# A change to a kernel

A Trainium2 kernel in raw Bass. Each change is traced through the code before it is run; then its result is given, and at the end why.

## The inputs

From the reference program:

~~~python
kernel_name = 'mk_lm_tower_d1_tok_ids768_r4_bd8a55'
~~~

The reference program's inputs, by name, type and shape:

~~~text
x: int32 [16, 128]
itok_BS_0_15: int32 [16, 128]
itok_BS_0_3: int32 [16, 128]
itok_BS_0_9999: int32 [16, 128]
itok_BS_0_2047: int32 [16, 128]
fside_BS_age_tau: float32 [16, 128]
fside_BS_delays_tau: float32 [16, 128]
L0_tok_word_table: float32 [8000, 192]
L0_tok_modalities_table: float32 [16, 192]
L0_tok_seg_table: float32 [4, 192]
L0_tok_npi_table: float32 [2500, 192]
L0_tok_posi_table: float32 [512, 192]
L0_tok_age_w: float32 [1, 191]
L0_tok_age_b: float32 [191]
L0_tok_age_w0: float32 [1, 1]
L0_tok_age_b0: float32 [1]
L0_tok_delay_w: float32 [1, 191]
L0_tok_delay_b: float32 [191]
L0_tok_delay_w0: float32 [1, 1]
L0_tok_delay_b0: float32 [1]
L0_tok_ln_gamma: float32 [192]
L0_tok_ln_beta: float32 [192]
L0_attn_qkv_w: float32 [576, 192]
L0_attn_qkv_b: float32 [576]
L0_attn_proj_w: float32 [192, 192]
L0_attn_proj_b: float32 [192]
L0_attn_q_norm_w: float32 [16]
L0_attn_k_norm_w: float32 [16]
L0_ffn_ln_w: float32 [192]
L0_ffn_w_router: float32 [192, 16]
L0_ffn_wi: float32 [16, 192, 768]
L0_ffn_wo: float32 [16, 768, 192]
~~~

## The kernel

This version passes the check below. Parts that the changes do not touch are left out, as marked.

~~~python
from contextlib import ExitStack
import concourse.bass as bass
from concourse import mybir
F32 = mybir.dt.float32
BF16 = mybir.dt.bfloat16
I32 = mybir.dt.int32
U32 = mybir.dt.uint32
ALU = mybir.AluOpType
ACT = mybir.ActivationFunctionType
AX = mybir.AxisListType.X
P = 128
NSEQ = 16
D = 192
HALF = D // 2
HEADS = 12
HD = D // HEADS
GROUPS = 3
CHUNKS = HEADS // GROUPS
HPAD = 32
NE = 16
CAP = 64
FF = 768
FC = FF // P
SLOTS = NSEQ * CAP
SPLIT = SLOTS // P
NLISTS = NE * SPLIT
WCOL = 2 * FF + FC * D
GW = GROUPS * HPAD
MODAL_V, SEG_V, WORD_V, NPI_V, POS_V = 16, 4, 8000, 2500, 512
T2V = D - 1
NPAIR = NSEQ // 2
NBLK = (NSEQ * P - NE) // P + NE
ROW = 2 * D + 1
BIG = float(1 << 20)
RSQRT_BITS = 1597463007.0
ROUND = 12582912.0
TWO_PI = 6.283185307179586
TWO_PI_HI = 6.28125
TWO_PI_LO = TWO_PI - TWO_PI_HI
PI_BELOW = 3.1415925
LN_EPS, NORM_EPS, RMS_EPS = 1e-12, 1e-5, 1e-6
SHARED = 7048
ARENA_FIRST = 10
def tower_kernel(nc, t, out):
    assert NBLK == 31
    ctx = ExitStack()
    with ctx:
        def sb(name, shape, dt=F32):
            return ctx.enter_context(nc.sbuf_tensor(name, shape, dt))
        sems = {}
        def sem(name):
            if name not in sems:
                sems[name] = ctx.enter_context(nc.semaphore("s_" + name))
            return sems[name]
# ... lines 55 to 57 left out
        def carver(ap, start, end):
            at = [start]
            def carve(cols):
                a = at[0]
                at[0] += cols
                assert at[0] <= end, (at[0], end)
                return ap[:, a:a + cols]
            return carve
# ... lines 66 to 81 left out
        pvT = [arena(HEADS * HPAD), share_a(HEADS * HPAD)]
        nT = oT
        probsT = [share_a(HEADS * P) for _ in range(2)]
        row = [share_a(ROW) for _ in range(2)]
        h1 = [share_a(D) for _ in range(2)]
        x2 = [share_a(D) for _ in range(2)]
        o_sb = [share_a(D) for _ in range(2)]
        wqkv = share_a(2 * 3 * D)[0:HALF + 1, :].rearrange("p (k f) -> p k f", k=2)
        wproj = share_a(2 * D)[0:HALF + 1, :].rearrange("p (k f) -> p k f", k=2)
        hidT = [share_b(FC * P) for _ in range(2)]
        res = [share_b(D) for _ in range(2)]
# ... lines 93 to 98 left out
        guardT = [sb(f"guardT{u}", [HEADS, P], BF16) for u in range(2)]
        wrout = sb("wrout", [HALF, 2, NE])
        vectors = sb("vectors", [P, 7, D])
        t2v_w, t2v_b = vectors[:, 0:2, :], vectors[:, 2:4, :]
# ... lines 103 to 132 left out
        psum = [ctx.enter_context(nc.psum_tensor(f"psum{u}", [P, 4, 512], F32)) for u in range(2)]
        psum_s = [psum[u][:, 0:3, :] for u in range(2)]
        psum_m = [psum[u][:, 3, :] for u in range(2)]
        def cols(tile, start, n):
            return tile[:, start:start + n]
        STATS, MV, RSTD1, MV2, RSTD2, MV3, RSTD3, SSQ, RSTDN = 0, 8, 10, 12, 14, 16, 18, 20, 22
        NMR1, NMR2, NMR3, STATS3, RSUM, TOP, NEGTOP, EXPS, ZSUM, ONEH, SCR = 24, 25, 26, 28, 72, 84, 92, 93, 109, 110, 126
        TOPF, PRIO, BASE, KEEP, DEST, SPLITNO = 144, 145, 146, 147, 148, 149
        pair_dram = nc.dram_tensor("pair_rows", [MODAL_V * SEG_V, D], F32).ap()
        rows = nc.dram_tensor("token_rows", [NSEQ * P, ROW], F32).ap()
        lists = nc.dram_tensor("expert_lists", [P * NLISTS, 1], F32).ap()
        def freed(eng, semaphore, value):
            if not isinstance(value, int) or value > 0:
                eng.wait_ge(semaphore, value)
        def seqs(i):
            return [(u, 2 * i + u) for u in range(2)]
        def phase_b(eng, blocks):
            both = (0, 1)
            blocks(0, 0, both, both)
            blocks(1, 2, both, both)
            with eng.Fori(1, NBLK // 4 - 1) as d:
                blocks(2 * d, 0, both, both)
                blocks(2 * d + 1, 2, both, both)
            blocks(NBLK // 2 - 3, 0, both, both)
            blocks(NBLK // 2 - 2, 2, both, (0,))
            blocks(NBLK // 2 - 1, 0, both, ())
            blocks(NBLK // 2, 2, (0,), ())
        def next_blocks(q):
            if isinstance(q, int) and q >= NBLK // 2 - 1:
                return (0,) if q == NBLK // 2 - 1 else ()
            return (0, 1)
        def further(i):
            return not isinstance(i, int) or i + 3 < NPAIR
        def phase_a(start, eng, back, route):
            start()
            back(0, True, True, False)
            with eng.Fori(1, NPAIR - 3) as i:
                back(i, True, True, True)
            back(NPAIR - 3, True, True, True)
            back(NPAIR - 2, True, False, True)
            back(NPAIR - 1, False, False, True)
            route(NPAIR - 1)
        assert ARENA_FIRST - 4 == NPAIR - 2
        EARLY = 4
        N_CONST = 6
        LG = 0
        block = ctx.enter_context(nc.Block())
        @block.sync
        def _(sp):
            def load(name, dst, src):
                sp.dma_start(dst, src).then_inc(sem(name), 16)
# ... lines 184 to 189 left out
            load("pair_stored", pair_dram, pair_table[:, 0:D])
            load("const", wqkv[0:HALF, 0, :], t["qkv_wT"][0:HALF, :])
            load("const", wqkv[0:HALF + 1, 1, :], t["qkv_wT"][HALF:D + 1, :])
            load("const", wproj[0:HALF, 0, :], t["proj_wT"][0:HALF, :])
            load("const", wproj[0:HALF + 1, 1, :], t["proj_wT"][HALF:D + 1, :])
            load("const", wrout[:, :, :], t["w_router"].rearrange("(k p) f -> p k f", p=HALF))
            load("const", qk_norm[:, :], t["qk_norm"])
            sp.wait_ge(sem("zeroed"), 1)
            load("lists0", lists.rearrange("(p q) o -> p (q o)", p=P), tokens[:, :])
            def load_expert(e):
                sp.dma_start(w_by_expert[0:HALF, e, 0:2 * FF].rearrange("p (k f) -> p k f", k=2),
                             t["wi"][e].rearrange("(k p) f -> p k f", p=HALF)).then_inc(sem("weights"), 16)
                sp.dma_start(w_by_expert[:, e, 2 * FF:WCOL].rearrange("p (k f) -> p k f", k=FC),
                             t["wo"][e].rearrange("(k p) f -> p k f", p=P)).then_inc(sem("weights"), 16)
            def load_expert_at(e):
                at = e * WCOL
                sp.dma_start(weights[0:HALF, bass.ds(at, 2 * FF)].rearrange("p (k f) -> p k f", k=2),
                             t["wi"][bass.ds(e, 1), :, :].rearrange("o (k p) f -> p (o k) f", p=HALF)).then_inc(sem("weights"), 16)
                sp.dma_start(weights[:, bass.ds(at + 2 * FF, FC * D)].rearrange("p (k f) -> p k f", k=FC),
                             t["wo"][bass.ds(e, 1), :, :].rearrange("o (k p) f -> p (o k) f", p=P)).then_inc(sem("weights"), 16)
            def store_and_load(i, experts):
                for u, n in seqs(i):
                    sp.wait_ge(sem("out0"), n + 1)
                    sp.dma_start(out[bass.ds(n * P, P), :], x2[u]).then_inc(sem("out_plain"), 16)
                    sp.dma_start(rows[bass.ds(n * P, P), :], row[u]).then_inc(sem("out_plain"), 16)
                for e in experts:
                    load_expert_at(e)
# ... lines 217 to 237 left out
        def _(pool):
# ... lines 239 to 241 left out
            def arrived(name, value):
                if isinstance(value, int):
                    pool.wait_ge(sem(name), value)
                else:
                    pool.wait_ge(sem(name), turn[name])
                    pool.reg_add(turn[name], turn[name], 1)
# ... lines 248 to 267 left out
            G = nc.gpsimd
            def gather_tables(i, u):
                n = 2 * i + u
                freed(pool, sem("summed"), 2 * i)
                G.tensor_copy(idx4[u][:, :], ids[:, bass.ds(n, 1), :].rearrange("p a k -> p (a k)")).then_inc(sem("idx4"), 1)
                arrived("idx4", n + 1)
                for k, table in enumerate((t["word_table"], t["npi_table"], t["posi_table"], pair_dram)):
                    if k == 3 and isinstance(i, int) and n == 0:
                        pool.wait_ge(sem("pair_stored"), 16)
                    G.indirect_dma_start(
                        out=terms[u][:, k * D:(k + 1) * D], out_offset=None, in_=table,
                        in_offset=bass.IndirectOffsetOnAxis(ap=idx4[u][:, k:k + 1], axis=0),
                    ).then_inc(sem(f"gathered{u}"), 16)
            def power(i, src, made, done):
                for u, n in seqs(i):
                    pool.wait_ge(sem(made), n + 1)
                    G.tensor_tensor(cols(small[u], src[1], 1), cols(small[u], src[0], 1), mhalf[:, :], ALU.pow).then_inc(sem(done), 1)
            def embed(i):
                power(i, (MV + 1, RSTD1), "var1", "rstd1")
            def scale_shift(i):
                for u, n in seqs(i):
                    h = h_all[:, bass.ds(n * D, D)]
                    pool.wait_ge(sem("ident"), 7)
                    pool.wait_ge(sem("ln1a"), n + 1)
                    G.tensor_tensor(h, h, gamma_bc, ALU.mult).then_inc(sem("ln1b"), 1)
                for u, n in seqs(i):
                    h = h_all[:, bass.ds(n * D, D)]
                    pool.wait_ge(sem("ident"), 7)
                    pool.wait_ge(sem("ln1b"), n + 1)
                    G.tensor_tensor(h, h, beta_bc, ALU.add).then_inc(sem("h"), 1)
                power(i, (MV2 + 1, RSTD2), "var2", "rstd2")
            def unrouted(i, u):
                n = 2 * i + u
                arrived("rp", n + 1)
                G.tensor_scalar(x2[u], row[u][:, 0:D], row[u][:, 2 * D:2 * D + 1], None, ALU.mult).then_inc(sem("rp_n"), 1)
                pool.wait_ge(sem("rp_n"), n + 1)
                G.tensor_tensor(x2[u], x2[u], row[u][:, D:2 * D], ALU.add).then_inc(sem("out0"), 1)
            def enlist(i, u):
                arrived("dest", 2 * i + u + 1)
                G.indirect_dma_start(
                    out=lists, out_offset=bass.IndirectOffsetOnAxis(ap=slot_i[u][:, :], axis=0),
                    in_=tok_col[u][:, :], in_offset=None, bounds_check=P * NLISTS - 1, oob_is_err=False,
                ).then_inc(sem("listed"), 16)
            def start():
                for i in range(2):
                    for u in range(2):
                        gather_tables(i, u)
                    embed(i)
                    if i == 0:
                        pool.wait_ge(sem("vectors"), 32)
                    scale_shift(i)
                for u in range(2):
                    gather_tables(2, u)
                pool.wait_ge(sem("lists0"), 16)
            def route(i):
                unrouted(i, 0)
                enlist(i, 0)
                enlist(i, 1)
                unrouted(i, 1)
            def back(i, with_front, with_tok, with_route):
                if with_tok:
                    embed(i + 2)
                if with_route:
                    route(i - 1)
                if with_tok:
                    scale_shift(i + 2)
                if further(i):
                    gather_tables(i + 3, 0)
                power(i, (MV3 + 1, RSTD3), "var3", "rstd3")
                for u, n in seqs(i):
                    pool.wait_ge(sem("x2"), n + 1)
                    G.tensor_tensor(row[u][:, D:2 * D], x2[u], h1[u], ALU.add).then_inc(sem("base"), 1)
                power(i, (SSQ, RSTDN), "ssq_e", "rstdn")
                if further(i):
                    gather_tables(i + 3, 1)
# ... lines 343 to 347 left out
            def gather_rows(q, k0, us):
                for u in us:
                    arrived("gidx", 2 * q + u + 1)
                    G.indirect_dma_start(
                        out=grow[k0 + u], out_offset=None, in_=rows,
                        in_offset=bass.IndirectOffsetOnAxis(ap=gidx[k0 + u][:, :], axis=0),
                    ).then_inc(sem(f"rows{k0 + u}"), 16)
            def blocks(q, k0, us, ahead):
                for u in us:
                    arrived("res", 2 * q + u + 1)
                    G.indirect_dma_start(
                        out=out, out_offset=bass.IndirectOffsetOnAxis(ap=oidx[u][:, :], axis=0),
                        in_=res[u], in_offset=None, bounds_check=NSEQ * P - 1, oob_is_err=False,
                    ).then_inc(sem(f"scattered{u}"), 16)
                gather_rows(q + 2, k0, ahead)
# ... lines 363 to 366 left out
        def _(act):
            S = nc.scalar
            def normalize(dst, src, u, rstd, nmr):
                return S.activation(dst, src, ACT.Identity, scale=cols(small[u], rstd, 1), bias=cols(small[u], nmr, 1))
            def sines(i):
                for u, n in seqs(i):
                    r = turns[u].rearrange("p (k d) -> p k d", k=2)
                    a = terms[u][:, 4 * D:6 * D].rearrange("p (k d) -> p k d", k=2)
                    act.wait_ge(sem("reduced"), n + 1)
                    S.activation(a[:, :, 0:T2V], r[:, :, 0:T2V], ACT.Sin).then_inc(sem("sin"), 1)
            def ln1(i):
                for u, n in seqs(i):
                    h = h_all[:, bass.ds(n * D, D)]
                    act.wait_ge(sem("nmr1"), n + 1)
                    normalize(h, h, u, RSTD1, NMR1).then_inc(sem("ln1a"), 1)
            def attn_in(i):
                for u, n in seqs(i):
                    act.wait_ge(sem("nmr2"), n + 1)
                    freed(act, sem("p_xT"), 2 * i)
                    normalize(xn[u], h_all[:, bass.ds(n * D, D)], u, RSTD2, NMR2).then_inc(sem("xn"), 1)
            def turn_x(i, u):
                act.wait_ge(sem("p_xT"), 2 * i + u + 1)
                S.copy(xT[u][0:HALF, :], psum_s[u][0:HALF, 2, 0:2 * P]).then_inc(sem("xT"), 1)
            def squared(i):
                for u, n in seqs(i):
                    act.wait_ge(sem("p_qkv"), n + 1)
                    freed(act, sem("ssqk0"), 2 * i)
                    S.activation(squares[u], psum_s[u][:, 0, 0:2 * D], ACT.Square).then_inc(sem("sq"), 1)
            def values(i, u):
                n = 2 * i + u
                act.wait_ge(sem("p_qkv"), n + 1)
                freed(act, sem("p_pv"), n - 1 if not isinstance(i, int) or i else 0)
                S.copy(v_aug[u].rearrange("p (h d) -> p h d", d=HPAD)[:, :, 0:HD],
                       psum_s[u][:, 1, 0:D].rearrange("p (h d) -> p h d", d=HD)).then_inc(sem("v"), 1)
            def copy_pv(i, u):
                act.wait_ge(sem("p_pv"), 2 * i + u + 1)
                S.copy(pvT[u], psum_m[u][:, 0:HEADS * HPAD]).then_inc(sem("pvT"), 1)
            def turn_16(i, u):
                n = 2 * i + u
                act.wait_ge(sem("p_kT"), n + 1)
                S.copy(kT16[u][0:GW, :], psum_s[u][0:GW, 2, :]).then_inc(sem("kT16"), 1)
                act.wait_ge(sem("p_qT0"), n + 1)
                S.activation(qT16[u][0:GW, :], psum_s[u][0:GW, 1, :], ACT.Copy, scale=qk_scale[0:GW, 0:1]).then_inc(sem("qT16"), 1)
            def turn_qk(i, u):
                S.copy(kT[u][0:GW, :], psum_s[u][0:GW, 2, :])
                for g in range(GROUPS):
                    r = slice(g * HPAD, (g + 1) * HPAD)
                    last = S.activation(qT[u][r, :].rearrange("p (c g t) -> p c g t", c=CHUNKS, g=GROUPS)[:, :, g, :],
                                        psum_s[u][r, 1, :].rearrange("p (c t) -> p c t", c=CHUNKS), ACT.Copy, scale=qk_scale[r, 0:1])
                last.then_inc(sem("qT"), 1)
            def turn_guard(i, u):
                act.wait_ge(sem("p_guardT"), 2 * i + u + 1)
                S.activation(guardT[u][:, :], psum_m[u][0:HEADS, 2 * P:3 * P], ACT.Copy, scale=-1.0).then_inc(sem("guardT"), 1)
            def turn_n(i):
                for u, n in seqs(i):
                    act.wait_ge(sem("p_nT"), n + 1)
                    S.copy(nT[u][0:HALF, :], psum_m[u][0:HALF, 2 * P:4 * P]).then_inc(sem("nT"), 1)
            def exp_logits(i):
                for u, n in seqs(i):
                    act.wait_ge(sem("negtop"), n + 1)
                    act.wait_ge(sem("topi"), n + 1)
                    S.activation(cols(small[u], EXPS, NE), psum_m[u][:, LG:LG + NE], ACT.Exp,
                                 bias=cols(small[u], NEGTOP, 1), accum_out=cols(small[u], ZSUM, 1)).then_inc(sem("zsum"), 1)
            def exp_scores(i, u):
                act.wait_ge(sem("p_sT"), 2 * i + u + 1)
                S.activation(probsT[u], psum_s[u].rearrange("p b c -> p (b c)"), ACT.Exp).then_inc(sem("probs"), 1)
            def start():
                sines(0)
                ln1(0)
                attn_in(0)
                sines(1)
                turn_x(0, 0)
                turn_x(0, 1)
                ln1(1)
                squared(0)
                values(0, 0)
                values(0, 1)
                act.wait_ge(sem("qk_scale"), 1)
                act.wait_ge(sem("zeros"), 4)
                for u in range(2):
                    turn_16(0, u)
                    turn_qk(0, u)
                turn_guard(0, 0)
                sines(2)
            def route(i):
                turn_n(i)
                exp_logits(i)
            def back(i, with_front, with_tok, with_route):
                turn_guard(i, 1)
                exp_scores(i, 0)
                if with_route:
                    turn_n(i - 1)
                if with_front:
                    attn_in(i + 1)
                exp_scores(i, 1)
                if with_front:
                    turn_x(i + 1, 0)
                    turn_x(i + 1, 1)
                if with_route:
                    exp_logits(i - 1)
                if with_tok:
                    ln1(i + 2)
                if with_front:
                    squared(i + 1)
                copy_pv(i, 0)
                if with_front:
                    values(i + 1, 0)
                copy_pv(i, 1)
                if with_front:
                    values(i + 1, 1)
                    turn_16(i + 1, 0)
                    turn_qk(i + 1, 0)
                for u, n in seqs(i):
                    act.wait_ge(sem("p_oT"), n + 1)
                    S.copy(oT[u][0:HALF, :], psum_m[u][0:HALF, 2 * P:4 * P]).then_inc(sem("oT"), 1)
                if with_front:
                    turn_16(i + 1, 1)
                    turn_qk(i + 1, 1)
                    turn_guard(i + 1, 0)
                for u, n in seqs(i):
                    act.wait_ge(sem("nmr3"), n + 1)
                    freed(act, sem("out_plain"), 64 * i)
                    normalize(x2[u], h1[u], u, RSTD3, NMR3).then_inc(sem("x2"), 1)
                for u, n in seqs(i):
                    act.wait_ge(sem("x2"), n + 1)
                    S.activation(o_sb[u], x2[u], ACT.Square, accum_out=cols(small[u], SSQ + 1, 1)).then_inc(sem("ssq"), 1)
                if further(i):
                    sines(i + 3)
            phase_a(start, act, back, route)
            def turn_rows(q, us, u):
                if u in us:
                    act.wait_ge(sem("b_gT"), 2 * q + u + 1)
                    S.copy(gT[u][0:HALF, :], psum[u][0:HALF, 2, 0:2 * P]).then_inc(sem("gT"), 1)
            def relu(q, u):
                act.wait_ge(sem("b_hid"), 2 * q + u + 1)
                freed(act, sem("b_y"), 2 * q + u - 1 if not isinstance(q, int) or q else 0)
                S.activation(hidT[u], psum[u][:, 0:2, :].rearrange("p b c -> p (b c)")[:, 0:FC * P], ACT.Relu).then_inc(sem("hidT"), 1)
            def blocks(q, k0, us, ahead):
                after = next_blocks(q)
                for u in us:
                    relu(q, u)
                for u in after:
                    turn_rows(q + 1, after, u)
            turn_rows(0, (0, 1), 0)
            turn_rows(0, (0, 1), 1)
            phase_b(act, blocks)
        @block.vector
        def _(dve):
            V = nc.vector
            logit_turn = dve.alloc_register("turn_logit")
            dve.reg_mov(logit_turn, 1)
            for u in range(2):
                for tile in (xT[u], oT[u]):
                    V.memset(tile[HALF:HALF + 1, :], 1.0).then_inc(sem("ones"), 1)
                V.memset(v_aug[u].rearrange("p (h d) -> p h d", d=HPAD)[:, :, HD:HD + 1], 1.0).then_inc(sem("ones"), 1)
                V.memset(v_aug[u].rearrange("p (h d) -> p h d", d=HPAD)[:, :, HD + 1:HPAD], 0.0).then_inc(sem("ones"), 1)
# ... lines 523 to 543 left out
            def reduce_args(i):
                a = [terms[u][:, 4 * D:6 * D].rearrange("p (k d) -> p k d", k=2) for u in range(2)]
                for u, n in seqs(i):
                    freed(dve, sem("summed"), 2 * i)
                    for k in range(2):
                        V.scalar_tensor_tensor(a[u][:, k, :], t2v_w[:, k, :], tau[:, k, bass.ds(n, 1)], t2v_b[:, k, :],
                                               ALU.mult, ALU.add).then_inc(sem("arg"), 1)
                r = [turns[u].rearrange("p (k d) -> p k d", k=2) for u in range(2)]
                for u, n in seqs(i):
                    dve.wait_ge(sem("arg"), 2 * n + 2)
                    freed(dve, sem("sin"), 2 * i)
                    V.tensor_scalar(r[u], a[u], 1.0 / TWO_PI, ROUND, ALU.mult, ALU.add).then_inc(sem("turn0"), 1)
                for u, n in seqs(i):
                    dve.wait_ge(sem("turn0"), n + 1)
                    V.tensor_scalar(r[u], r[u], ROUND, None, ALU.subtract).then_inc(sem("turn1"), 1)
            def reduce_args_on(i):
                a = [terms[u][:, 4 * D:6 * D].rearrange("p (k d) -> p k d", k=2) for u in range(2)]
                r = [turns[u].rearrange("p (k d) -> p k d", k=2) for u in range(2)]
                for u, n in seqs(i):
                    x = a[u][:, :, 0:T2V]
                    dve.wait_ge(sem("turn1"), n + 1)
                    V.scalar_tensor_tensor(x, r[u][:, :, 0:T2V], -TWO_PI_HI, x, ALU.mult, ALU.add).then_inc(sem("turn2"), 1)
                for u, n in seqs(i):
                    x, y = a[u][:, :, 0:T2V], r[u][:, :, 0:T2V]
                    dve.wait_ge(sem("turn2"), n + 1)
                    V.scalar_tensor_tensor(y, y, -TWO_PI_LO, x, ALU.mult, ALU.add).then_inc(sem("turn3"), 1)
                for u, n in seqs(i):
                    y = r[u][:, :, 0:T2V]
                    dve.wait_ge(sem("turn3"), n + 1)
                    V.tensor_scalar(y, y, PI_BELOW, -PI_BELOW, ALU.min, ALU.max).then_inc(sem("reduced"), 1)
# ... lines 574 to 586 left out
            def shift(i, mv_at, rstd_at, nmr_at, tag):
                for u, n in seqs(i):
                    s = small[u]
                    dve.wait_ge(sem("rstd" + tag), n + 1)
                    V.scalar_tensor_tensor(cols(s, nmr_at, 1), cols(s, mv_at, 1), -1.0, cols(s, rstd_at, 1),
                                           ALU.mult, ALU.mult).then_inc(sem("nmr" + tag), 1)
            def h_of(u, n):
                return h_all[:, bass.ds(n * D, D)]
            def sum_terms(i):
                for u, n in seqs(i):
                    dve.wait_ge(sem("sin"), n + 1)
                    dve.wait_ge(sem(f"gathered{u}"), 64 * (i + 1))
                    V.tensor_reduce(h_of(u, n), terms[u].rearrange("p (k d) -> p d k", k=6), AX, ALU.add).then_inc(sem("summed"), 1)
                variance(i, h_of, "summed", "var1", STATS, MV, LN_EPS, "1")
            def second_norm(i):
                variance(i, h_of, "h", "var2", STATS, MV2, NORM_EPS, "2")
                shift(i, MV2, RSTD2, NMR2, "2")
# ... lines 604 to 624 left out
            def guard(i, u):
                dve.wait_ge(sem("p_guard"), 2 * i + u + 1)
                V.tensor_reduce(guard16[u][:, :].rearrange("p (c g) -> p g c", c=CHUNKS),
                                psum_s[u].rearrange("p g (c m) -> p g c m", m=P), AX,
                                ALU.max).then_inc(sem("guard"), 1)
            def attended(i, u):
                n = 2 * i + u
                pv = psum_m[u][:, 0:HEADS * HPAD].rearrange("p (h d) -> p h d", d=HPAD)
                dve.wait_ge(sem("p_pvback"), n + 1)
                freed(dve, sem("ssq"), 2 * i)
                V.reciprocal(cols(small[u], RSUM, HEADS), pv[:, :, HD]).then_inc(sem("rsum"), 1)
                dve.wait_ge(sem("rsum"), n + 1)
                V.tensor_tensor(o_sb[u].rearrange("p (h d) -> p h d", d=HD), pv[:, :, 0:HD],
                                cols(small[u], RSUM, HEADS).unsqueeze(2).broadcast_to([P, HEADS, HD]),
                                ALU.mult).then_inc(sem("o"), 1)
            def residual(i):
                for u, n in seqs(i):
                    dve.wait_ge(sem("p_y"), n + 1)
                    freed(dve, sem("base"), 2 * i)
                    V.tensor_tensor(h1[u], psum_m[u][:, 0:D], h_of(u, n), ALU.add).then_inc(sem("h1"), 1)
                variance(i, lambda u, n: h1[u], "h1", "var3", STATS3, MV3, NORM_EPS, "3")
            def experts_in(i):
                for u, n in seqs(i):
                    s = small[u]
                    dve.wait_ge(sem("ssq"), n + 1)
                    V.tensor_scalar(cols(s, SSQ, 1), cols(s, SSQ + 1, 1), 1.0 / D, RMS_EPS, ALU.mult, ALU.add).then_inc(sem("ssq_e"), 1)
                for u, n in seqs(i):
                    dve.wait_ge(sem("rstdn"), n + 1)
                    freed(dve, sem("out_plain"), 64 * i)
                    V.scalar_tensor_tensor(row[u][:, 0:D], x2[u], cols(small[u], RSTDN, 1), lnw_bc,
                                           ALU.mult, ALU.mult).then_inc(sem("normed"), 1)
            def choose(i):
                for u, n in seqs(i):
                    if isinstance(i, int):
                        dve.wait_ge(sem("p_logit"), n + 1)
                    else:
                        dve.wait_ge(sem("p_logit"), logit_turn)
                        dve.reg_add(logit_turn, logit_turn, 1)
                    V.max(cols(small[u], TOP, 8), psum_m[u][:, LG:LG + NE]).then_inc(sem("top"), 1)
                for u, n in seqs(i):
                    s = small[u]
                    dve.wait_ge(sem("top"), n + 1)
                    V.tensor_scalar(cols(s, NEGTOP, 1), cols(s, TOP, 1), -1.0, None, ALU.mult).then_inc(sem("negtop"), 1)
                    V.max_index(top_i[u][:, :], cols(s, TOP, 8), psum_m[u][:, LG:LG + NE]).then_inc(sem("topi"), 1)
                for u, n in seqs(i):
                    dve.wait_ge(sem("topi"), n + 1)
# ... lines 671 to 677 left out
            def place(i):
                for u, n in seqs(i):
                    s = small[u]
                    dve.wait_ge(sem("zsum"), n + 1)
                    V.reciprocal(row[u][:, 2 * D:2 * D + 1], cols(s, ZSUM, 1)).then_inc(sem("rp"), 1)
                    freed(dve, sem("listed"), 32 * i)
                    V.tensor_copy(tok_col[u][:, :], token_iota[:, bass.ds(n, 1)]).then_inc(sem("tokcol"), 1)
                    dve.wait_ge(sem("p_prio"), n + 1)
                    V.scalar_tensor_tensor(cols(s, SCR, NE), psum_m[u][:, LG + NE:LG + 2 * NE], 1.0, cols(s, ONEH, NE), ALU.mult, ALU.mult,
                                           accum_out=cols(s, PRIO, 1)).then_inc(sem("prio"), 1)
                    dve.wait_ge(sem("total"), n + 1)
                    V.scalar_tensor_tensor(cols(s, EXPS, NE), total[:, :], 1.0, cols(s, ONEH, NE), ALU.mult, ALU.mult,
                                           accum_out=cols(s, BASE, 1)).then_inc(sem("basep"), 1)
                    V.scalar_tensor_tensor(total[:, :], psum_m[u][:, LG + 2 * NE:LG + 3 * NE], float(CAP), total[:, :],
                                           ALU.min, ALU.add).then_inc(sem("total"), 1)
                for u, n in seqs(i):
# ... lines 694 to 704 left out
                    V.scalar_tensor_tensor(cols(s, DEST, 1), cols(s, BASE, 1), float(NLISTS), cols(s, KEEP, 1), ALU.mult, ALU.add).then_inc(sem("dest2"), 1)
                for u, n in seqs(i):
                    s = small[u]
                    dve.wait_ge(sem("dest2"), n + 1)
                    dve.wait_ge(sem("dest1"), n + 1)
                    V.scalar_tensor_tensor(cols(s, DEST, 1), cols(s, SPLITNO, 1), 1.0 - P * NLISTS, cols(s, DEST, 1), ALU.mult, ALU.add).then_inc(sem("dest3"), 1)
                for u, n in seqs(i):
                    s = small[u]
                    dve.wait_ge(sem("dest3"), n + 1)
                    V.scalar_tensor_tensor(cols(s, DEST, 1), cols(s, TOPF, 1), float(SPLIT), cols(s, DEST, 1), ALU.mult, ALU.add).then_inc(sem("dest4"), 1)
                for u, n in seqs(i):
                    dve.wait_ge(sem("dest4"), n + 1)
                    dve.wait_ge(sem("tokcol"), n + 1)
                    V.tensor_scalar(slot_i[u][:, :], cols(small[u], DEST, 1), float(NLISTS), None, ALU.subtract).then_inc(sem("dest"), 1)
            def start():
                reduce_args(0)
                reduce_args_on(0)
                sum_terms(0)
                shift(0, MV, RSTD1, NMR1, "1")
                second_norm(0)
                reduce_args(1)
                reduce_args_on(1)
                sum_terms(1)
                shift(1, MV, RSTD1, NMR1, "1")
                dve.wait_ge(sem("const"), 16 * N_CONST)
                V.scalar_tensor_tensor(qk_scale[:, :], qk_norm[:, 0:1], HD ** -0.5, qk_norm[:, 1:2], ALU.mult, ALU.mult).then_inc(sem("qk_scale"), 1)
                dve.wait_ge(sem("zeros"), 4)
                head_norm(0)
                guard(0, 0)
                guard(0, 1)
                second_norm(1)
                reduce_args(2)
                reduce_args_on(2)
            def route(i):
                choose(i)
                place(i)
            def back(i, with_front, with_tok, with_route):
                if with_tok:
                    sum_terms(i + 2)
                if with_route:
                    choose(i - 1)
                if with_tok:
                    shift(i + 2, MV, RSTD1, NMR1, "1")
                if with_route:
                    place(i - 1)
                if with_front:
                    head_norm(i + 1)
                attended(i, 0)
                if further(i):
                    reduce_args(i + 3)
                attended(i, 1)
                if with_tok:
                    second_norm(i + 2)
                residual(i)
                if with_front:
                    guard(i + 1, 0)
                shift(i, MV3, RSTD3, NMR3, "3")
                if further(i):
                    reduce_args_on(i + 3)
                if with_front:
                    guard(i + 1, 1)
                experts_in(i)
            phase_a(start, dve, back, route)
            steps = [0]
            def planned(ins):
                steps[0] += 1
                ins.then_inc(sem("plan"), 1)
                dve.wait_ge(sem("plan"), steps[0])
            dve.wait_ge(sem("total"), NSEQ + 1)
            big, big2 = (shared[:, 512 * k:512 * k + NBLK * NE].rearrange("p (j e) -> p j e", e=NE) for k in range(2))
            nb, cum, ones = (cols(plan, a, NE) for a in (16, 32, 48))
            nth, ej, before, within, length, late = (cols(plan, 112 + 32 * a, NBLK) for a in range(6))
            over_k = shared[:, 1024:1024 + NE * SPLIT].rearrange("p (e k) -> p e k", k=SPLIT)
            def over(v):
                return v.unsqueeze(1).broadcast_to([P, NBLK, NE])
            planned(V.memset(ones, 1.0))
            planned(V.scalar_tensor_tensor(over_k, total[:, :].unsqueeze(2).broadcast_to([P, NE, SPLIT]), float(P),
                                           list_edge[:, :].unsqueeze(1).broadcast_to([P, NE, SPLIT]), ALU.add, ALU.is_gt))
            planned(V.tensor_reduce(nb, over_k, AX, ALU.add))
            planned(V.tensor_tensor_scan(cum, ones, nb, 0.0, ALU.mult, ALU.add))
            planned(V.tensor_scalar(nth, blk_idx[:, :], 1.0, cum[:, NE - 1:NE], ALU.add, ALU.min))
            planned(V.tensor_tensor(big, over(cum), nth.unsqueeze(2).broadcast_to([P, NBLK, NE]), ALU.is_lt))
            planned(V.tensor_reduce(ej, big, AX, ALU.add))
            planned(V.tensor_scalar(blk_col[:, :], ej, float(WCOL), None, ALU.mult))
            V.tensor_copy(cols(plan, 399, 1), ones[:, 0:1]).then_inc(sem("blk_col"), 1)
            planned(V.tensor_tensor(big2, big, over(nb), ALU.mult))
            planned(V.tensor_reduce(before, big2, AX, ALU.add))
            planned(V.scalar_tensor_tensor(within, nth, 1.0, before, ALU.subtract, ALU.subtract))
            planned(V.scalar_tensor_tensor(blk_list[:, :], ej, float(SPLIT), within, ALU.mult, ALU.add))
            dve.wait_ge(sem("tokens"), 16)
            def pick_rows(q, k0, us):
                for u in us:
                    j = 2 * q + u
                    at = dve.value_load(blk_list[0:1, bass.ds(j, 1)], min_val=0, max_val=NLISTS - 1)
                    if not isinstance(q, int) or q >= 2:
                        dve.wait_ge(sem(f"rows{k0 + u}"), 8 * (q - k0 // 2))
                    V.tensor_copy(gidx[k0 + u][:, :], tokens[:, bass.ds(at, 1)]).then_inc(sem("gidx"), 1)
            def take_wi(q, us):
                for u in us:
                    at = dve.value_load(blk_col[0:1, bass.ds(2 * q + u, 1)], min_val=0, max_val=(NE - 1) * WCOL)
                    freed(dve, sem("b_hid"), 2 * q + u - 1 if not isinstance(q, int) or q else 0)
                    V.tensor_copy(wi_now[u][0:HALF, :], weights[0:HALF, bass.ds(at, 2 * FF)]).then_inc(sem("wi_now"), 1)
            def blocks(q, k0, us, ahead):
                pick_rows(q + 2, k0, ahead)
                take_wi(q + 1, next_blocks(q))
                for u in us:
                    j = 2 * q + u
                    at = dve.value_load(blk_list[0:1, bass.ds(j, 1)], min_val=0, max_val=NLISTS - 1)
                    freed(dve, sem(f"scattered{u}"), 16 * q)
                    V.tensor_tensor(oidx[u][:, :], tokens[:, bass.ds(at, 1)], blk_pen[:, bass.ds(j, 1)], ALU.add).then_inc(sem("oidx"), 1)
                    dve.wait_ge(sem("b_y"), j + 1)
# ... lines 816 to 822 left out
            planned(V.tensor_tensor(big2, big, over(total[:, :]), ALU.mult))
            planned(V.tensor_reduce(length, big2, AX, ALU.add))
            planned(V.tensor_scalar(within, within, float(P), token_iota[:, 0:1], ALU.mult, ALU.add))
            planned(V.tensor_tensor(within, within, length, ALU.is_ge))
            planned(V.tensor_tensor(late, blk_idx[:, :], nth, ALU.is_ge))
            planned(V.tensor_tensor(within, within, late, ALU.add))
            planned(V.tensor_scalar(blk_pen[:, :], within, BIG, None, ALU.mult))
            dve.wait_ge(sem("weights"), 32 * NE)
            take_wi(0, (0, 1))
            phase_b(dve, blocks)
        @block.tensor
        def _(pe):
            T = nc.tensor
            def halves(dst, src, done):
                T.transpose(dst(0), src[:, 0:HALF], ident[:, :])
                T.transpose(dst(1), src[:, HALF:D], ident[:, :]).then_inc(sem(done), 1)
            def over_d(dst, xt, w, start, width, bias):
                k1 = HALF + 1 if bias else HALF
                T.matmul(dst, xt[0:HALF, 0:P], w[0:HALF, 0, start:start + width], start=True, stop=False)
                return T.matmul(dst, xt[0:k1, P:2 * P], w[0:k1, 1, start:start + width], start=False, stop=True)
            def k_pad(u):
                return qk_pad[u][:, HEADS * HPAD:]
            def turn_x(i, u):
                pe.wait_ge(sem("xn"), 2 * i + u + 1)
                freed(pe, sem("probs"), 2 * i + u - 1)
                halves(lambda k: psum_s[u][0:HALF, 2, k * P:(k + 1) * P], xn[u], "p_xT")
            def qkv(i, u):
                pe.wait_ge(sem("xT"), 2 * i + u + 1)
                over_d(psum_s[u][:, 0, 0:2 * D], xT[u], wqkv, 0, 2 * D, True)
                over_d(psum_s[u][:, 1, 0:D], xT[u], wqkv, 2 * D, D, True).then_inc(sem("p_qkv"), 1)
            def turn_qk(i, u):
                n = 2 * i + u
                pe.wait_ge(sem("qk"), n + 1)
                for c in range(CHUNKS):
                    last = T.transpose(psum_s[u][0:GW, 2, c * P:(c + 1) * P], k_pad(u)[:, c * GW:(c + 1) * GW], ident[:, :])
                last.then_inc(sem("p_kT"), 1)
                pe.wait_ge(sem("v"), n + 1)
                for c in range(CHUNKS):
                    last = T.transpose(psum_s[u][0:GW, 1, c * P:(c + 1) * P], qk_pad[u][:, c * GW:(c + 1) * GW], ident[:, :])
                last.then_inc(sem("p_qT0"), 1)
            def guard_scores(i, u):
                n = 2 * i + u
                pe.wait_ge(sem("qT16"), n + 1)
                pe.wait_ge(sem("kT16"), n + 1)
                pe.wait_ge(sem("qT"), n + 1)
                for h in range(HEADS):
                    c, g = divmod(h, GROUPS)
                    rows_ = slice(g * HPAD, g * HPAD + HD)
                    last = T.matmul(psum_s[u][:, g, c * P:(c + 1) * P], qT16[u][rows_, c * P:(c + 1) * P],
                                    kT16[u][rows_, c * P:(c + 1) * P], start=True, stop=True)
                last.then_inc(sem("p_guard"), 1)
            def turn_guard(i, u):
                pe.wait_ge(sem("guard"), 2 * i + u + 1)
                T.matmul(psum_m[u][0:HEADS, 2 * P:3 * P], guard16[u][:, :], identb[:, 2, :], start=True, stop=True).then_inc(sem("p_guardT"), 1)
            def scores_T(i, u):
                pe.wait_ge(sem("guard"), 2 * i + u + 1)
                flat = psum_s[u].rearrange("p b c -> p (b c)")
                for c in range(CHUNKS):
                    at, end = c * GROUPS * P, (c + 1) * GROUPS * P
                    while at < end:
                        to = min(end, (at // 512 + 1) * 512)
                        T.matmul(flat[:, at:to], kT[u][0:GW, c * P:(c + 1) * P], qT[u][0:GW, at:to], start=at % 512 == 0, stop=False)
                        at = to
            def subtract_guard(i, u):
                pe.wait_ge(sem("guardT"), 2 * i + u + 1)
                flat = psum_s[u].rearrange("p b c -> p (b c)")
                for h in range(HEADS):
                    last = T.matmul(flat[:, h * P:(h + 1) * P], identb[0:HEADS, 2, h:h + 1].broadcast_to([HEADS, P]),
                                    guardT[u][:, :], start=False, stop=h % 4 == 3)
                last.then_inc(sem("p_sT"), 1)
            def attend(i, u):
                pe.wait_ge(sem("probs"), 2 * i + u + 1)
                freed(pe, sem("total"), 2 * i + 1 if not isinstance(i, int) or i else 0)
                for h in range(HEADS):
                    c, g = divmod(h, P // HPAD)
                    last = T.matmul(psum_m[u][g * HPAD:(g + 1) * HPAD, c * P:(c + 1) * P], v_aug[u][:, h * HPAD:(h + 1) * HPAD],
                                    probsT[u][:, h * P:(h + 1) * P], start=True, stop=True)
                last.then_inc(sem("p_pv"), 1)
            def turn_pv(i, u):
                pe.wait_ge(sem("pvT"), 2 * i + u + 1)
                for c in range(HEADS * HPAD // P):
                    last = T.transpose(psum_m[u][:, c * P:(c + 1) * P], pvT[u][:, c * P:(c + 1) * P], ident[:, :])
                last.then_inc(sem("p_pvback"), 1)
            def turn_o(i, u):
                pe.wait_ge(sem("o"), 2 * i + u + 1)
                halves(lambda k: psum_m[u][0:HALF, (2 + k) * P:(3 + k) * P], o_sb[u], "p_oT")
            def project(i, u):
                pe.wait_ge(sem("oT"), 2 * i + u + 1)
                over_d(psum_m[u][:, 0:D], oT[u], wproj, 0, D, True).then_inc(sem("p_y"), 1)
            def turn_n(i, u):
                pe.wait_ge(sem("normed"), 2 * i + u + 1)
                halves(lambda k: psum_m[u][0:HALF, (2 + k) * P:(3 + k) * P], row[u], "p_nT")
            def logits(i, u):
                pe.wait_ge(sem("nT"), 2 * i + u + 1)
                over_d(psum_m[u][:, LG:LG + NE], nT[u], wrout, 0, NE, False).then_inc(sem("p_logit"), 1)
            def places(i, u):
                n = 2 * i + u
                pe.wait_ge(sem("oneh16"), n + 1)
                pe.wait_ge(sem("zsum"), n + 1)
                T.matmul(psum_m[u][:, LG + NE:LG + 2 * NE], identb[:, 0, :], onehot16[u][:, :], start=True, stop=True)
                T.matmul(psum_m[u][:, LG + 2 * NE:LG + 3 * NE], identb[:, 1, :], onehot16[u][:, :], start=True, stop=True).then_inc(sem("p_prio"), 1)
            def start():
                for stage in (turn_x, qkv, turn_qk, guard_scores):
                    for u in range(2):
                        stage(0, u)
                turn_guard(0, 0)
            def route(i):
                for stage in (turn_n, logits, places):
                    for u in range(2):
                        stage(i, u)
            def back(i, with_front, with_tok, with_route):
                scores_T(i, 0)
                subtract_guard(i, 0)
                turn_guard(i, 1)
                if with_route:
                    turn_n(i - 1, 0)
                scores_T(i, 1)
                subtract_guard(i, 1)
                if with_route:
                    turn_n(i - 1, 1)
                if with_route:
                    logits(i - 1, 0)
                    logits(i - 1, 1)
                if with_front:
                    turn_x(i + 1, 0)
                if with_front:
                    turn_x(i + 1, 1)
                    qkv(i + 1, 0)
                if with_route:
                    places(i - 1, 0)
                    places(i - 1, 1)
                if with_front:
                    qkv(i + 1, 1)
                attend(i, 0)
                attend(i, 1)
                turn_pv(i, 0)
                if with_front:
                    turn_qk(i + 1, 0)
                turn_pv(i, 1)
                if with_front:
                    turn_qk(i + 1, 1)
                turn_o(i, 0)
                turn_o(i, 1)
                project(i, 0)
                project(i, 1)
                if with_front:
                    guard_scores(i + 1, 0)
                    guard_scores(i + 1, 1)
                    turn_guard(i + 1, 0)
            pe.wait_ge(sem("ident"), 7)
            pe.wait_ge(sem("ones"), 8)
            pe.wait_ge(sem("const"), 16 * N_CONST)
            phase_a(start, pe, back, route)
            pe.wait_ge(sem("blk_col"), 1)
            def turn_rows(q, k0, us, u):
                if u in us:
                    pe.wait_ge(sem(f"rows{k0 + u}"), 8 * (q - k0 // 2) + 16)
                    halves(lambda k: psum[u][0:HALF, 2, k * P:(k + 1) * P], grow[k0 + u], "b_gT")
            def blocks(q, k0, us, ahead):
                at = [pe.value_load(blk_col[0:1, bass.ds(2 * q + u, 1)], min_val=0, max_val=(NE - 1) * WCOL) for u in us]
                after = next_blocks(q)
                for u in us:
                    pe.wait_ge(sem("gT"), 2 * q + u + 1)
                    pe.wait_ge(sem("wi_now"), 2 * q + u + 1)
                    freed(pe, sem("hidT"), 2 * q + u - 1 if not isinstance(q, int) or q else 0)
                    for c in range(FC):
                        for k in range(2):
                            w0 = k * FF + c * P
                            last = T.matmul(psum[u][:, c // 4, (c % 4) * P:(c % 4 + 1) * P], wi_now[u][0:HALF, w0:w0 + P],
                                            gT[u][0:HALF, k * P:(k + 1) * P], start=k == 0, stop=k == 1)
                    last.then_inc(sem("b_hid"), 1)
                for u in range(2):
                    turn_rows(q + 1, 2 - k0, after, u)
                for u in us:
                    pe.wait_ge(sem("hidT"), 2 * q + u + 1)
                    freed(pe, sem("res"), 2 * q)
                    for c in range(FC):
                        last = T.matmul(psum[u][:, 3, 0:D], hidT[u][:, c * P:(c + 1) * P],
                                        weights[:, bass.ds(at[u] + 2 * FF + c * D, D)], start=c == 0, stop=c == FC - 1)
                    last.then_inc(sem("b_y"), 1)
            turn_rows(0, 0, (0, 1), 0)
            turn_rows(0, 0, (0, 1), 1)
            pe.wait_ge(sem("weights"), 32 * NE)
            phase_b(pe, blocks)
def kernel(**inputs):
    import numpy as np
    import concourse.bacc as bacc
    from concourse.bass_utils import run_bass_kernel_spmd
    a = {k: np.asarray(v) for k, v in inputs.items()}
    tok = "L0_tok_"
    ids = [a["x"], a["itok_BS_0_9999"], a["itok_BS_0_2047"], a["itok_BS_0_15"], a["itok_BS_0_3"]]
    qk_norm = np.zeros((GROUPS, HPAD, 2), a["L0_attn_q_norm_w"].dtype)
    qk_norm[:, :HD, 0] = a["L0_attn_q_norm_w"]
    qk_norm[:, :HD, 1] = a["L0_attn_k_norm_w"]
    arrays = {
        "ids": np.stack([x.T for x in ids]),
        "taus": np.stack([a["fside_BS_age_tau"].T, a["fside_BS_delays_tau"].T]),
        "word_table": a[tok + "word_table"],
        "npi_table": a[tok + "npi_table"],
        "posi_table": a[tok + "posi_table"],
# ... lines 1023 to 1036 left out
    t = {k[3:]: nc.dram_tensor(k, v.shape, mybir.dt.from_np(v.dtype), kind="ExternalInput").ap()
         for k, v in arrays.items()}
    out = nc.dram_tensor("tower_out", [NSEQ * P, D], F32, kind="ExternalOutput").ap()
# ... lines 1040 to 1043 left out
~~~

## The check

Each version is built for the chip and then run in the instruction-level simulator with its race detector on. The run must end, and the outputs must be finite and agree with the reference within bounds. A version can fail by a data race, a semaphore race, a deadlock, NaN or inf, wrong values, a read of memory that it has not written, or a refusal by the build. The simulator fills memory that was never written with NaN and refuses most reads of bytes that still belong to an earlier tile.

## Change 1, to the kernel above

~~~diff
--- before.py
+++ after.py
@@ -417,10 +417,9 @@
             def turn_guard(i, u):
                 act.wait_ge(sem("p_guardT"), 2 * i + u + 1)
                 S.activation(guardT[u][:, :], psum_m[u][0:HEADS, 2 * P:3 * P], ACT.Copy, scale=-1.0).then_inc(sem("guardT"), 1)
-            def turn_n(i):
-                for u, n in seqs(i):
-                    act.wait_ge(sem("p_nT"), n + 1)
-                    S.copy(nT[u][0:HALF, :], psum_m[u][0:HALF, 2 * P:4 * P]).then_inc(sem("nT"), 1)
+            def turn_n(i, u):
+                act.wait_ge(sem("p_nT"), 2 * i + u + 1)
+                S.copy(nT[u][0:HALF, :], psum_m[u][0:HALF, 2 * P:4 * P]).then_inc(sem("nT"), 1)
             def exp_logits(i):
                 for u, n in seqs(i):
                     act.wait_ge(sem("negtop"), n + 1)
@@ -449,18 +448,21 @@
                 turn_guard(0, 0)
                 sines(2)
             def route(i):
-                turn_n(i)
+                turn_n(i, 0)
+                turn_n(i, 1)
                 exp_logits(i)
             def back(i, with_front, with_tok, with_route):
                 turn_guard(i, 1)
                 exp_scores(i, 0)
                 if with_route:
-                    turn_n(i - 1)
+                    turn_n(i - 1, 0)
                 if with_front:
                     attn_in(i + 1)
+                    turn_x(i + 1, 0)
                 exp_scores(i, 1)
-                if with_front:
-                    turn_x(i + 1, 0)
+                if with_route:
+                    turn_n(i - 1, 1)
+                if with_front:
                     turn_x(i + 1, 1)
                 if with_route:
                     exp_logits(i - 1)
@@ -755,9 +757,9 @@
                 attended(i, 1)
                 if with_tok:
                     second_norm(i + 2)
+                if with_front:
+                    guard(i + 1, 0)
                 residual(i)
-                if with_front:
-                    guard(i + 1, 0)
                 shift(i, MV3, RSTD3, NMR3, "3")
                 if further(i):
                     reduce_args_on(i + 3)
@@ -873,6 +875,7 @@
                 last.then_inc(sem("p_guard"), 1)
             def turn_guard(i, u):
                 pe.wait_ge(sem("guard"), 2 * i + u + 1)
+                freed(pe, sem("h1"), 2 * i + u - 1 if not isinstance(i, int) or i else 0)
                 T.matmul(psum_m[u][0:HEADS, 2 * P:3 * P], guard16[u][:, :], identb[:, 2, :], start=True, stop=True).then_inc(sem("p_guardT"), 1)
             def scores_T(i, u):
                 pe.wait_ge(sem("guard"), 2 * i + u + 1)
@@ -937,36 +940,36 @@
                 if with_route:
                     turn_n(i - 1, 0)
                 scores_T(i, 1)
+                if with_front:
+                    turn_x(i + 1, 0)
                 subtract_guard(i, 1)
                 if with_route:
                     turn_n(i - 1, 1)
+                if with_front:
+                    qkv(i + 1, 0)
+                    turn_x(i + 1, 1)
                 if with_route:
                     logits(i - 1, 0)
                     logits(i - 1, 1)
                 if with_front:
-                    turn_x(i + 1, 0)
-                if with_front:
-                    turn_x(i + 1, 1)
-                    qkv(i + 1, 0)
+                    qkv(i + 1, 1)
                 if with_route:
                     places(i - 1, 0)
                     places(i - 1, 1)
-                if with_front:
-                    qkv(i + 1, 1)
                 attend(i, 0)
                 attend(i, 1)
                 turn_pv(i, 0)
+                turn_pv(i, 1)
                 if with_front:
                     turn_qk(i + 1, 0)
-                turn_pv(i, 1)
-                if with_front:
                     turn_qk(i + 1, 1)
                 turn_o(i, 0)
                 turn_o(i, 1)
+                if with_front:
+                    guard_scores(i + 1, 0)
                 project(i, 0)
                 project(i, 1)
                 if with_front:
-                    guard_scores(i + 1, 0)
                     guard_scores(i + 1, 1)
                     turn_guard(i + 1, 0)
             pe.wait_ge(sem("ident"), 7)
~~~

### Trace

1. The diff, hunk by hunk.
   - ACT `turn_n` becomes per-`u`: it waits `p_nT`, copies `psum_m[u]` columns 256:512 to `nT[u]`, and increments `nT`.
   - ACT `route` calls it twice. ACT `back` runs `turn_n(i-1,0)`, `attn_in(i+1)`, `turn_x(i+1,0)`, `exp_scores(i,1)`, `turn_n(i-1,1)`, `turn_x(i+1,1)`.
   - DVE `back` puts `guard(i+1,0)` before `residual(i)`.
   - PE `turn_guard` gains a wait on `h1` >= 2i+u-1.
   - PE `back` moves `turn_x(i+1,0)` between `scores_T(i,1)` and `subtract_guard(i,1)`. It moves `qkv(i+1,0)` and `turn_x(i+1,1)` before `logits`, and `qkv(i+1,1)` before `places`.
   - PE `turn_pv(i,1)` goes before `turn_qk(i+1,0)`, and `guard_scores(i+1,0)` goes before `project(i,0)`.

2. ACT `turn_n`. The old loop waited n+1 with n = 2i+u, and the new wait is `2 * i + u + 1`, so the value is the same. Called with i-1, u=0 waits 2i-1 and u=1 waits 2i. `nT` still receives u=0 before u=1, so `logits` waits of 2i-1 and 2i count the same increments. In `back(0)`, `with_route` is false and both calls vanish on ACT and on PE.

3. Does `nT[1]`, which is `oT[1]`, get overwritten too early? Its former reader is `project(i-1,1)` on PE. The copy waits for `p_nT` = 2i, incremented by a transpose issued after that project. The Trainium skill's TensorE page says matmuls start and complete in program order, so the read is over.

4. PE `turn_x(i+1,0)` writes `psum_s[0]` bank 2. Its waits are `xn` >= 2i+3 and `probs` >= 2(i+1)+0-1 = 2i+1. The second is `exp_scores(i,0)`, the last reader of banks 0 to 2 of `psum[0]`. For i=0 it waits `probs` >= 1; for i=5 it is 11, and `exp_scores(5,0)` is the eleventh increment. For u=1 the value is 2i+2, reached by `exp_scores(i,1)`.

5. Does the transpose break the open accumulation in `psum_s[1]` between `scores_T(i,1)` and `subtract_guard(i,1)`? By the skill's PSUM page, a first matmul clears the bits of its own 2 KiB bank only. The transpose is in `psum[0]` bank 2 and the open groups are in `psum[1]` banks 0 to 2. The bits of the score groups survive.

6. Circular waits around that spot. ACT stands at `turn_x(i+1,0)` waiting `p_xT` >= 2i+3 before it runs `exp_scores(i,1)`.
   - PE gets there after `subtract_guard(i,0)` (needs `guardT` 2i+1), `turn_guard(i,1)` (`guard` 2i+2, `h1` 2i), `turn_n(i-1,0)` (`normed` 2i-1) and `scores_T(i,1)` (`guard` 2i+2).
   - `guardT` 2i+1 is from ACT's previous pass; the others are from DVE's previous pass.
   - PE `turn_x(i+1,0)` then needs `xn` 2i+3 and `probs` 2i+1, both issued by ACT before it blocks.
   - `attn_in(i+1)` needs `p_xT` 2i+2, from the previous pass, and `nmr2` of pair i+1, made by `second_norm(i+1)` in DVE pass i-1 or in `start`.
   
   The wait is met.

7. Next on PE: `subtract_guard(i,1)` needs `guardT` 2i+2, which ACT gives at the head of `back`. That lets ACT pass `exp_scores(i,1)`. `turn_n(i-1,1)` needs `normed` 2i from DVE's previous pass. `qkv(i+1,0)` needs `xT` 2i+3, already copied by ACT. `turn_x(i+1,1)` needs `probs` 2i+2 and `xn` 2i+4. ACT's `turn_n(i-1,1)` needs `p_nT` 2i, given before `qkv`. `logits` needs `nT` 2i, and ACT issues that before blocking on `p_xT` 2i+4, so no cycle appears.

8. `qkv(i+1,0)` writes banks 0 and 1 of `psum[0]`. Their reader `exp_scores(i,0)` finished by step 4, and ACT's copy from bank 2 is behind `xT`. `xT[0]` was last read by `qkv(i,0)`, earlier on PE than the `p_xT` that ACT waits for. `qkv(i+1,1)` before `places` needs `xT` 2i+4. ACT reaches `turn_x(i+1,1)` before `exp_logits(i-1)`, so it does not depend on `places`.

9. `places(i-1,u)` still waits `oneh16` and `zsum`. DVE's `max` and `max_index` precede `exp_logits` through `topi`, which keeps the ACT read of bank 3 apart from DVE's and from PE's write. The end of `choose` is not printed; its place in DVE order is unchanged.

10. `turn_pv(i,1)` before `turn_qk(i+1,0)`: it needs `pvT` 2i+2. ACT reaches `copy_pv(i,1)` after `squared(i+1)`, `copy_pv(i,0)` and `values(i+1,0)`. Those need `p_qkv` 2i+4, `p_pv` 2i+1 and `ssqk0` for the earlier pair, none of which comes from PE `turn_qk(i+1,0)`. `values(i+1,1)` needs `p_pv` 2i+2 from `attend(i,1)`. ACT waits for `p_kT` only after all of these.

11. PE `turn_qk(i+1,1)` before `turn_o`: `qk` 2i+4 comes from `head_norm(i+1)`, which DVE runs before `attended(i,0)`. The body of `head_norm` is left out; its printed position is unchanged and its result precedes the same writes.

12. `guard_scores(i+1,0)` overwrites banks 0 to 2 of `psum[0]`. It waits `qT16`, `kT16` and `qT`, each 2i+3. The `kT` copy has no increment of its own, but ACT is strict FIFO and the final `qT` activation carries `qT`. ACT does these before its `oT` copies. So PE is not held behind `project`, and ACT is not held by it.

13. DVE now waits `p_guard` 2i+3 before `residual(i)`. That increment comes before `project(i,0)` on PE, so both queues advance. `guard16[0]` was last read by `turn_guard(i,0)`, before `guard_scores(i+1,0)` in PE order, so its overwrite is ordered.

14. What did the old order protect? `residual(i)` reads `psum_m[0]` columns 0:192, and PE `turn_guard(i+1,0)` writes columns 256:384 of that same bank. The old `guard` increment came after the residual reads. Now it comes before, and a bank conflict is the suspicion.
    - The added `freed(pe, sem("h1"), 2 * i + u - 1 ...)` with pair i+1, u=0 gives 2i+1. `h1` is incremented only by `residual`, on the PSUM-reading instruction: pair i, u=0 is increment 2i+1. Exact.
    - For u=1 of pair i+1 the value is 2i+2, the read of `psum_m[1]`.
    - Numbers: `turn_guard(1,0)` waits 1, `turn_guard(1,1)` waits 2, `turn_guard(4,0)` waits 7, `turn_guard(7,1)` waits 14. Pair 0 as an int gives 0 and no wait; in the loop, i+1 is an expression and the wait is emitted.
    
    The conflict is closed for PE, and ACT's `turn_guard` read follows through `p_guardT`.

15. Can the `h1` wait hang? `turn_guard(i+1,0)` stands after both projects, so `p_y` is given. `residual(i)` also waits `base` 2i, Pool's previous pair. `turn_guard(i+1,1)` needs `h1` 2i+2, also already reachable. All increments come from one in-order queue, so no different increment can meet it.

16. `scores_T(i+1,0)` also waits `guard`, but writes only `psum_s[0]`, whose last DVE reader is `guard` itself. `turn_n(i,u)` waits `normed`, later than `residual(i)`. No other user relied on the old order in the printed lines.

17. Last pass, i=7: PE runs `scores_T(7,1)`, `subtract_guard(7,1)`, `turn_n(6,1)`, `logits`, `places`. ACT runs `turn_n(6,0)`, `exp_scores(7,1)`, `turn_n(6,1)`, `exp_logits(6)`. They match. The arena carving in the left-out lines could alias buffers; nothing printed shows an alias that the new order breaks.

18. Weighing: no cycle, no unordered access and no changed value was found. The riskiest new access is PE `turn_guard(i+1,0)` writing bank 3 beside DVE's residual read; the new `h1` wait closes it. The forecast is a pass, with hidden aliasing as the remaining doubt.

Verdict before the run: it passes the check (chance of passing: 88 in 100).

### Result

The version passed the check.

## Why change 1 passed

A near version failed with a data race:

~~~text
PsumBankConflict: PSUM bank conflict (core 0): PE WRITE(psum0) and the earlier DVE READ(psum0) both use PSUM bank 3, partitions 0-31, and nothing orders them: the earlier instruction is DVE instruction #173 and engine PE is only synchronized with DVE instructions through #172.
Prior Instruction I-1741 : DVE TensorTensor wait:S[s_p_y]>=1 out=[dt.float32@shared_set+4226:[[7048, 128], [1, 192]]] in=[dt.float32@psum0_set+1536:[[2048, 128], [1, 192]], dt.float32@weights_set+39040:[[43008, 128], [1, 192]]] op=AluOpType.add  update:S[s_h1]++1
[cut]
~~~

From that version to this one:

~~~diff
--- before.py
+++ after.py
@@ -876,4 +876,5 @@
             def turn_guard(i, u):
                 pe.wait_ge(sem("guard"), 2 * i + u + 1)
+                freed(pe, sem("h1"), 2 * i + u - 1 if not isinstance(i, int) or i else 0)
                 T.matmul(psum_m[u][0:HEADS, 2 * P:3 * P], guard16[u][:, :], identb[:, 2, :], start=True, stop=True).then_inc(sem("p_guardT"), 1)
             def scores_T(i, u):
~~~

The weak place is bank 3 of `psum[u]`. `residual(i)` on DVE reads `psum_m[u][:, 0:D]`, and PE's `turn_guard(i + 1, u)` writes columns 256:384 of the same bank. The columns are disjoint, but the skill's PSUM page states the deciding rule: two engines must be kept apart by bank and quadrant, not by address.

In the kernel before the change, `guard(i + 1, 0)` followed `residual(i)` on DVE, so PE's wait on `guard` also covered the residual reads. The move put that increment first.

The added `freed(pe, sem("h1"), 2 * i + u - 1 ...)` restores the order. For `turn_guard(1, 0)` it waits for 1, which is the increment on the read of `psum_m[0]` itself. For `turn_guard(1, 1)` it waits for 2, the read of `psum_m[1]`.

The near version differs only in lacking this line. Its message names DVE #173, a TensorTensor that waits `s_p_y>=1`, reads psum0 at +1536 (bank 3, column 0) and updates `s_h1`. That is pair 0, u=0 of `residual`. PE is ordered only through #172, likely `guard(1, 0)`. The PE writer's own line is cut; it is likely `turn_guard(1, 0)`, the write that the added wait guards.

The trace in hindsight. The forecast was right. Step 14 decided it: it asked what the old order had protected, found the shared bank 3 despite disjoint columns, and matched `h1` 2i+1 and 2i+2 to the two residual reads. Recounted, 1, 2, 7 and 14 all hold. Steps 9, 11 and 17 touched left-out lines (`choose`, `head_norm`, the arena carving). The pass shows that the simulator met no alias fault and no cycle among the reordered queues; it settles nothing about a chip.

To carry over. When an increment moves ahead of another instruction on its own queue, list what its waiters were also ordered behind, and compare PSUM accesses by bank and quadrant rather than by columns.
